# A change to a kernel

A Trainium2 kernel in Tile for eight cores. Each change is traced through the code before it is run; then its result is given, and at the end why.

## The reference

~~~python
import numpy as np
import jax
import jax.numpy as jnp
def _softmax(x, axis=-1):
    return jax.nn.softmax(x, axis=axis)
def _gelu(x):
    return jax.nn.gelu(x, approximate=True)
def _silu(x):
    return jax.nn.silu(x)
def _sigmoid(x):
    return jax.nn.sigmoid(x)
def _layernorm(x, axis=-1, eps=1e-05):
    m = jnp.mean(x, axis=axis, keepdims=True)
    v = jnp.var(x, axis=axis, keepdims=True)
    return (x - m) / jnp.sqrt(v + eps)
def _scatter_add(tgt, idx, src, axis=0):
    return tgt.at[idx].add(src)
def _segment_sum(src, seg, n):
    return jax.ops.segment_sum(src, seg, n)
kernel_name = 'mk_xattn_seq_d1_seqx_r4_30b351'
def setup_float32(seed: int=0):
    np.random.seed(seed)
    _w = jnp.asarray
    def _rec_inputs():
        import jax
        import jax.numpy as jnp
        _rk = jax.random.key(0)
        x = -0.0001233 + 1 * jax.random.normal(jax.random.fold_in(_rk, 1), (128, 128, 320), jnp.float32)
        _lenS = 128 - jax.random.randint(jax.random.fold_in(_rk, 7), (128,), 0, max(1, 128 // 4) + 1, jnp.int32)
        _lenS2 = 128 - jax.random.randint(jax.random.fold_in(_rk, 8), (128,), 0, max(1, 128 // 4) + 1, jnp.int32)
        _ctx_2048P = jax.random.normal(jax.random.fold_in(_rk, 11), (128, 16, 512), jnp.float32)
        _ctx_2048c = jax.random.dirichlet(jax.random.fold_in(_rk, 511), 0.3 * jnp.ones((16,), jnp.float32), (128, 128))
        _ctx_2048t = jnp.einsum('bsk,bkd->bsd', _ctx_2048c, _ctx_2048P)
        _ctx_2048t = _ctx_2048t * jax.lax.rsqrt(jnp.mean(jnp.square(_ctx_2048t)) + 1e-12) * 0.953939
        ctx_2048 = 0.00266749 + 0.998873 * (_ctx_2048t + 0.3 * jax.random.normal(jax.random.fold_in(_rk, 611), (128, 128, 512), jnp.float32))
        return (x, ctx_2048)
    x, ctx_2048 = _rec_inputs()
    def _L0_xattn_setup():
        import jax, jax.numpy as jnp
        import numpy as np
        B, S, C = (2, 1024, 320)
        CA = 512
        HEADS = 20
        HD = C // HEADS
        N_TXT, N_OBJ, N_OTH, N_IP = (77, 4, 4, 16)
        SCALE_OBJ = SCALE_OTH = SCALE_IP = 1.0
        RESCALE = 1.0
        def _heads(x):
            b, l, _ = x.shape
            return x.reshape(b, l, HEADS, HD).transpose(0, 2, 1, 3)
        def _merge(x):
            b, h, l, d = x.shape
            return x.transpose(0, 2, 1, 3).reshape(b, l, h * d)
        def _sdpa(q, k, v):
            scale = 1.0 / np.sqrt(HD).astype(np.float32)
            s = jnp.einsum('bhqd,bhkd->bhqk', q, k) * scale
            p = jax.nn.softmax(s, axis=-1)
            return jnp.einsum('bhqk,bhkd->bhqd', p, v)
        key = jax.random.key(0)
        ks = jax.random.split(key, 16)
        g = lambda k, shp, fan: jax.random.normal(k, shp, jnp.float32) / np.sqrt(fan).astype(np.float32)
        return {'hidden_states': jax.random.normal(ks[0], (B, S, C), jnp.float32), 'encoder_hidden_states': jax.random.normal(ks[1], (B, N_TXT + N_OBJ + N_OTH + N_IP, CA), jnp.float32), 'to_q_w': g(ks[2], (C, C), C), 'to_k_w': g(ks[3], (CA, C), CA), 'to_v_w': g(ks[4], (CA, C), CA), 'to_k_object_w': g(ks[5], (CA, C), CA), 'to_v_object_w': g(ks[6], (CA, C), CA), 'to_k_others_w': g(ks[7], (CA, C), CA), 'to_v_others_w': g(ks[8], (CA, C), CA), 'to_k_ip_w': g(ks[9], (CA, C), CA), 'to_v_ip_w': g(ks[10], (CA, C), CA), 'to_out_w': g(ks[11], (C, C), C), 'to_out_b': jnp.zeros((C,), jnp.float32)}
    _L0_xattn_all = _L0_xattn_setup()
    _L0_xattn_in = {k: v for k, v in _L0_xattn_all.items() if k in ('to_q_w', 'to_k_w', 'to_v_w', 'to_k_object_w', 'to_v_object_w', 'to_k_others_w', 'to_v_others_w', 'to_k_ip_w', 'to_v_ip_w', 'to_out_w', 'to_out_b')}
    del _L0_xattn_all
    return {'x': x, 'ctx_2048': ctx_2048, 'L0_xattn_to_q_w': _L0_xattn_in['to_q_w'], 'L0_xattn_to_k_w': _L0_xattn_in['to_k_w'], 'L0_xattn_to_v_w': _L0_xattn_in['to_v_w'], 'L0_xattn_to_k_object_w': _L0_xattn_in['to_k_object_w'], 'L0_xattn_to_v_object_w': _L0_xattn_in['to_v_object_w'], 'L0_xattn_to_k_others_w': _L0_xattn_in['to_k_others_w'], 'L0_xattn_to_v_others_w': _L0_xattn_in['to_v_others_w'], 'L0_xattn_to_k_ip_w': _L0_xattn_in['to_k_ip_w'], 'L0_xattn_to_v_ip_w': _L0_xattn_in['to_v_ip_w'], 'L0_xattn_to_out_w': _L0_xattn_in['to_out_w'], 'L0_xattn_to_out_b': _L0_xattn_in['to_out_b']}
def reference_float32(x, ctx_2048, L0_xattn_to_q_w, L0_xattn_to_k_w, L0_xattn_to_v_w, L0_xattn_to_k_object_w, L0_xattn_to_v_object_w, L0_xattn_to_k_others_w, L0_xattn_to_v_others_w, L0_xattn_to_k_ip_w, L0_xattn_to_v_ip_w, L0_xattn_to_out_w, L0_xattn_to_out_b):
    import jax
    import jax.numpy as jnp
    def _L0_xattn_ref(hidden_states, encoder_hidden_states, to_q_w, to_k_w, to_v_w, to_k_object_w, to_v_object_w, to_k_others_w, to_v_others_w, to_k_ip_w, to_v_ip_w, to_out_w, to_out_b):
        import jax, jax.numpy as jnp
        import numpy as np
        B, S, C = (2, 1024, 320)
        CA = 512
        HEADS = 20
        HD = C // HEADS
        N_TXT, N_OBJ, N_OTH, N_IP = (77, 4, 4, 16)
        SCALE_OBJ = SCALE_OTH = SCALE_IP = 1.0
        RESCALE = 1.0
        def _heads(x):
            b, l, _ = x.shape
            return x.reshape(b, l, HEADS, HD).transpose(0, 2, 1, 3)
        def _merge(x):
            b, h, l, d = x.shape
            return x.transpose(0, 2, 1, 3).reshape(b, l, h * d)
        def _sdpa(q, k, v):
            scale = 1.0 / np.sqrt(HD).astype(np.float32)
            s = jnp.einsum('bhqd,bhkd->bhqk', q, k) * scale
            p = jax.nn.softmax(s, axis=-1)
            return jnp.einsum('bhqk,bhkd->bhqd', p, v)
        residual = hidden_states
        end = N_TXT
        ehs_txt = encoder_hidden_states[:, :end]
        ehs_obj = encoder_hidden_states[:, end:end + N_OBJ]
        ehs_oth = encoder_hidden_states[:, end + N_OBJ:end + N_OBJ + N_OTH]
        ehs_ip = encoder_hidden_states[:, end + N_OBJ + N_OTH:]
        q = _heads(hidden_states @ to_q_w)
        h_txt = _sdpa(q, _heads(ehs_txt @ to_k_w), _heads(ehs_txt @ to_v_w))
        h_obj = _sdpa(q, _heads(ehs_obj @ to_k_object_w), _heads(ehs_obj @ to_v_object_w))
        h_oth = _sdpa(q, _heads(ehs_oth @ to_k_others_w), _heads(ehs_oth @ to_v_others_w))
        h_ip = _sdpa(q, _heads(ehs_ip @ to_k_ip_w), _heads(ehs_ip @ to_v_ip_w))
        out = _merge(h_txt) + SCALE_OBJ * _merge(h_obj) + SCALE_OTH * _merge(h_oth) + SCALE_IP * _merge(h_ip)
        out = out @ to_out_w + to_out_b
        out = (out + residual) / RESCALE
        return out
    x = _L0_xattn_ref(x, ctx_2048, L0_xattn_to_q_w, L0_xattn_to_k_w, L0_xattn_to_v_w, L0_xattn_to_k_object_w, L0_xattn_to_v_object_w, L0_xattn_to_k_others_w, L0_xattn_to_v_others_w, L0_xattn_to_k_ip_w, L0_xattn_to_v_ip_w, L0_xattn_to_out_w, L0_xattn_to_out_b)
    return x
_drawn_inputs = setup_float32
def setup_float32(seed=0):
    import zlib
    import numpy as np
    out = dict(_drawn_inputs(seed))
    spreads = {'L0_xattn_to_out_b': (0.0, 0.1)}
    factors = {}
    for name, (base, spread) in spreads.items():
        noise = np.random.default_rng([zlib.crc32(name.encode()), seed]).standard_normal(out[name].shape)
        drawn = base * np.exp(spread * noise) if base else spread * noise
        out[name] = jnp.asarray(drawn.astype(out[name].dtype))
    for name, factor in factors.items():
        out[name] = (out[name] * factor).astype(out[name].dtype)
    return out
def setup_inputs():
    return {k: jnp.asarray(v).astype(jnp.bfloat16) for k, v in setup_float32(0).items()}
def reference(**inputs):
    out = reference_float32(**{k: v.astype(jnp.float32) for k, v in inputs.items()})
    return jax.tree.map(lambda v: v.astype(jnp.bfloat16), out)
~~~

## The kernel

This version passes the check below.

~~~python
import contextlib
import itertools
from concourse import mybir, bass
from concourse.libnrt import get_dma_mask_from_physical, logical_to_physical_core_id, PhysicalAddress
from concourse.masks import make_identity
P = 128
BF = mybir.dt.bfloat16
F32 = mybir.dt.float32
AF = mybir.ActivationFunctionType
ALU = mybir.AluOpType
AX = mybir.AxisListType
NB, S, C, CA, H, D = 16, 128, 320, 512, 20, 16
SEGS = [(0, 0, 77, 0), (3, 85, 128, 77)]
NK = 120
PFX = "L0_xattn_to_"
WK = ["k_w", "k_object_w", "k_others_w", "k_ip_w"]
WV = ["v_w", "v_object_w", "v_others_w", "v_ip_w"]
NCHUNK = 8
PER = NB // NCHUNK
NLAND = 4
SEND = 17
BIG = 2.0 ** 90
PE_SUM, PE_RES = 6, 7
SPLIT = 5
TR, OP, LATE, EARLY = 13, 15, 8, 2
PTB = (3, 3, 3)
MANUAL = {mybir.EngineType.SP, mybir.EngineType.Pool}
def input_shard_spec():
    return {}
def kernel(tc, ins, outs):
    nc = tc.nc
    x, ctx = ins["x"], ins["ctx_2048"]
    out = outs[0]
    ov = out.rearrange("b q c -> q b c")
    w = {k[len(PFX):]: v for k, v in ins.items() if k.startswith(PFX)}
    NG = NB // 4
    keep = contextlib.ExitStack()
    const = keep.enter_context(tc.sbuf_pool(name="const", bufs=1))
    ps = keep.enter_context(tc.psum_pool(name="ps", bufs=2))
    with (
        keep,
        contextlib.ExitStack() as fast,
    ):
        big = fast.enter_context(tc.sbuf_pool(name="big", bufs=1))
        work = fast.enter_context(tc.sbuf_pool(name="work", bufs=2))
        wq = const.tile([P, 6, C], BF, name="wq")
        wkv = [const.tile([P, 4, 2 * C], BF, name=f"wkv{s}") for s in range(4)]
        wo = const.tile([P, 3, C], BF, name="wo")
        bias = const.tile([P, C], BF, name="bias")
        xTs = [big.tile([P, 5, 256], BF, name=f"xT{g}") for g in range(NG)]
        cTs = [big.tile([P, 4, 512], BF, name=f"cT{g}") for g in range(NG)]
        vaug = [big.tile([P, 4, 4, H, D + 1], BF, name=f"vaug{i}") for i in range(2)]
        st = [big.tile([P, 4, H, D + 1], BF, name=f"st{i}") for i in range(2)]
        wide = lambda j: PER * C + 2 * (j % NLAND == NLAND - 1)
        mine = [big.tile([P, wide(j)], BF, name=f"mine{j}") for j in range(NCHUNK)]
        land = [big.tile([P, 7, wide(j)], BF, name=f"land{j}") for j in range(NLAND)]
        ident = const.tile([P, P], BF, name="ident")
        mk = const.tile([P, 4], F32, name="mk")
        me = const.tile([P, 1], F32, name="me")
        mo = const.tile([P, 1], F32, name="mo")
        rsum = const.tile([P, 4 * H], F32, name="rsum")
        esum = const.tile([P, NB, 3], F32, name="esum")
        ones = const.tile([P, 1], BF, name="ones")
        spsum = ps.tile([P, 2, 512], F32, name="s", tag="s")
        pid = nc.sync.partition_id()
        def load_xT(g):
            src = x[bass.ds(pid * NB + 4 * g, 4)].rearrange("b (i t) c -> (b i) (t c)", t=2)
            nc.sync.dma_start_transpose(out=xTs[g][:], in_=src)
        def load_cT(g):
            nc.sync.dma_start_transpose(out=cTs[g][:], in_=ctx[bass.ds(pid * NB + 4 * g, 4)].rearrange("b s c -> (b s) c"))
        def load_xn(g):
            xn = work.tile([P, 4, C], BF, name="xn")
            nc.sync.dma_start(out=xn[:], in_=x[bass.ds(pid * NB + 4 * g, 4)].rearrange("b q c -> q b c"))
            return xn
        def load_k(eng, s):
            eng.dma_start(out=wkv[s][:, :, 0:C], in_=w[WK[s]].rearrange("(k p) c -> p k c", p=P))
        def load_v(eng, s):
            eng.dma_start(out=wkv[s][:, :, C:2 * C], in_=w[WV[s]].rearrange("(k p) c -> p k c", p=P))
        qw, ow = w["q_w"], w["out_w"]
        nc.scalar.dma_start(out=wq[:, 0:2, :], in_=qw[0:256].rearrange("(k p) c -> p k c", p=P))
        nc.scalar.dma_start(out=wq[0:64, 2, :], in_=qw[256:320])
        nc.scalar.dma_start(out=wq[64:128, 3, :], in_=qw[0:64])
        nc.scalar.dma_start(out=wq[:, 4:6, :], in_=qw[64:320].rearrange("(k p) c -> p k c", p=P))
        load_k(nc.scalar, 0)
        load_xT(0)
        cs = const.tile([NB, 8, CA], BF, name="cs")
        nc.sync.dma_start(out=cs[:], in_=ctx[bass.ds(pid * NB, NB), 77:85, :])
        load_cT(0)
        for i in (3, 1, 2):
            load_k(nc.sync, i)
        for i in (0, 3, 1, 2):
            load_v(nc.sync, i)
        load_xT(1)
        junk = const.tile([P, 512], BF, name="junk")
        nc.gpsimd.memset(junk[:], 0.0)
        nc.vector.memset(wq[64:128, 2, :], 0.0)
        nc.vector.memset(wq[0:64, 3, :], 0.0)
        nc.gpsimd.memset(mk[:], 1.0)
        nc.gpsimd.memset(rsum[:], 0.0)
        nc.gpsimd.memset(ones[:], 1.0)
        nc.gpsimd.memset(land[-1][:, :, PER * C:], 0.0)
        nc.gpsimd.memset(mine[-1][:, PER * C:], 0.0)
        nc.gpsimd.affine_select(out=mk[:], in_=mk[:], pattern=[[-32, 4]], compare_op=ALU.is_ge, fill=0.0, base=0, channel_multiplier=1)
        nc.gpsimd.affine_select(out=mk[:], in_=mk[:], pattern=[[32, 4]], compare_op=ALU.is_ge, fill=0.0, base=15, channel_multiplier=-1)
        nc.vector.tensor_reduce(out=me[:], in_=mk[:], axis=AX.X, op=ALU.add)
        nc.vector.tensor_scalar(mo[:], me[:], -1.0, 1.0, ALU.mult, ALU.add)
        make_identity(nc, ident[:])
        nc.vector.memset(vaug[0][:], 0.0)
        nc.vector.memset(st[0][:, :, :, D:D + 1], 1.0)
        nc.vector.memset(st[1][:, :, :, D:D + 1], 1.0)
        nc.gpsimd.memset(vaug[1][:], 0.0)
        def misc(shape, dt=F32):
            return ps.tile(shape, dt, name="m", tag="m")
        def proj(g, zs):
            xT, cT = xTs[g], cTs[g]
            if g not in res:
                q = work.tile([P, 5, 256], BF, name="q")
                ke = work.tile([P, 5, 256], BF, name="ke")
                ko = work.tile([P, 5, 256], BF, name="ko")
                kr = work.tile([P, 3, 512], BF, name="kr")
                res[g] = (q, ke, ko, vaug[g % 2], kr)
            q, ke, ko, va, kr = res[g]
            s1 = st[g % 2]
            nz = len(zs)
            nb, z0 = 2 * nz, zs[0]
            bsl = slice(z0, 4, 3 - nz)
            zsl = slice(z0, z0 + nz)
            csl = slice(128 * z0, 128 * (z0 + nz))
            def keys(t, row, a=0, b=NK):
                if isinstance(row, int):
                    return t[:, row, 0:256].rearrange("p (z s) -> p z s", z=2)[:, zsl, a:b]
                return t[:, row, 0:256].rearrange("p n (z s) -> p n z s", z=2)[:, :, zsl, a:b]
            ks = {0: [(0, 0), (1, 1), (2, 2)], 1: [(3, 2), (4, 3), (5, 4)]}
            cv = cT[:].rearrange("p k (b s) -> p k b s", b=4)
            xv = xT[:].rearrange("p k (b i) -> p k b i", b=4)
            def kvproj(col):
                pk = misc([P, nb, 128])
                for s, a, b, o in SEGS:
                    for k in range(4):
                        nc.tensor.matmul(pk[:, :, o:o + b - a], lhsT=wkv[s][:, k, col:col + 128], rhs=cv[:, k, bsl, a:b],
                                         start=k == 0, stop=k == 3)
                return pk
            def kvhalf(pk, i, col):
                for s, a, b, o in SEGS:
                    for k in range(4):
                        for n in range(2):
                            nc.tensor.matmul(pk[64 * n:64 * n + 64, i, :, o:o + b - a], lhsT=wkv[s][:, k, col:col + 64],
                                             rhs=cv[:, k, 2 * n + z0:2 * n + z0 + nz, a:b], start=k == 0, stop=k == 3)
            for m in range(2):
                pq = misc([P, 2, nb, 64])
                for par in range(2):
                    for n, (kw, kx) in enumerate(ks[par]):
                        nc.tensor.matmul(pq[:, par], lhsT=wq[:, kw, m * 128:m * 128 + 128], rhs=xv[:, kx, bsl, :], start=n == 0, stop=n == 2)
                qv = q[:, 2 * m:2 * m + 2, csl].rearrange("p n (b i t) -> p t (n b) i", b=nz, t=2) if nz == 2 else \
                    q[:, 2 * m:2 * m + 2, csl].rearrange("p n (i t) -> p t n i", t=2)
                nc.scalar.copy(qv, pq[:])
                yield
            pq = misc([P, 2, nz, 64])
            for par in range(2):
                for n, (kw, kx) in enumerate(ks[par]):
                    for h in range(2):
                        nc.tensor.matmul(pq[64 * h:64 * h + 64, par], lhsT=wq[:, kw, 256:320],
                                         rhs=xv[:, kx, 2 * h + z0:2 * h + z0 + nz, :], start=n == 0, stop=n == 2)
            nc.scalar.copy(q[:, 4, csl].rearrange("p (b i t) -> p t b i", b=nz, t=2), pq[:])
            yield
            for m in range(2):
                pk = kvproj(128 * m)
                pv_ = pk[:, :, 0:NK].rearrange("p (n b) s -> p n b s", n=2)
                nc.scalar.activation(keys(ke, slice(2 * m, 2 * m + 2)), pv_, AF.Copy, scale=me[:])
                nc.vector.tensor_scalar(keys(ko, slice(2 * m, 2 * m + 2)), pv_, mo[:], None, ALU.mult)
                for dst, src in ((ke, kes), (ko, kos)):
                    nc.gpsimd.tensor_copy(keys(dst, slice(2 * m, 2 * m + 2), NK, P), src[:, m, g, :, zsl, :])
                yield
            pk = misc([P, 2, nz, 128])
            kvhalf(pk, 0, 256)
            kvhalf(pk, 1, C)
            nc.scalar.activation(keys(ke, 4), pk[:, 0, :, 0:NK], AF.Copy, scale=me[:])
            nc.vector.tensor_scalar(keys(ko, 4), pk[:, 0, :, 0:NK], mo[:], None, ALU.mult)
            for dst, src in ((ke, kes), (ko, kos)):
                for n in range(2):
                    rr = slice(64 * n, 64 * n + 64)
                    nc.gpsimd.tensor_copy(keys(dst, 4, NK, P)[rr], src[rr, 2, g, n, zsl, :])
            nc.scalar.copy(keys(kr, 0), pk[:, 1, :, 0:NK])
            yield
            for m in range(2):
                pk = kvproj(384 + 128 * m)
                nc.scalar.copy(kr[:, 1 + m, :].rearrange("p (n z s) -> p n z s", n=2, z=2)[:, :, zsl, 0:NK],
                               pk[:, :, 0:NK].rearrange("p (n b) s -> p n b s", n=2))
                yield
            for z in zs:
                tv = misc([P, 5, 128], BF)
                nc.tensor.transpose(tv[0:NK, 0], kr[:, 0, z * 128:z * 128 + NK], ident[:])
                for n in range(2):
                    c0 = (2 * n + z) * 128
                    for m in range(2):
                        nc.tensor.transpose(tv[0:NK, 1 + 2 * n + m], kr[:, 1 + m, c0:c0 + NK], ident[:])
                nc.vector.tensor_copy(s1[0:NK, z:4:2, 0:4, 0:D], tv[0:NK, 0].rearrange("p (b h d) -> p b h d", b=2, d=D))
                nc.vector.tensor_copy(s1[0:NK, z:4:2, 4:H, 0:D], tv[0:NK, 1:5].rearrange("p (b m) (h d) -> p b (m h) d", b=2, d=D))
                if z == zs[-1]:
                    if zs[0] == 0:
                        for s in (1, 2):
                            nc.sync.dma_start(out=vaug[g % 2][NK + 4 * (s - 1):NK + 4 * s, :, s],
                                              in_=vdram[:, :, :].rearrange("(s t b) h d -> s t b h d", s=2, t=4)[s - 1, :, 4 * g:4 * g + 4])
                    for s, a, b, o in SEGS:
                        nc.sync.dma_start(out=va[o:o + b - a, bsl, s], in_=s1[o:o + b - a, bsl])
                yield
        kes = const.tile([P, 3, NG, 2, 2, 8], BF, name="kes")
        kos = const.tile([P, 3, NG, 2, 2, 8], BF, name="kos")
        vsp = const.tile([P, H, D + 1], BF, name="vsp")
        vdram = nc.dram_tensor("vdram", [P, H, D + 1], BF)
        def specials():
            csT = const.tile([P, 4, P], BF, name="csT")
            tc_ = misc([P, 4, 8, NB], BF)
            for k in range(4):
                for t in range(8):
                    nc.tensor.transpose(tc_[:, k, t], cs[:, t, 128 * k:128 * k + 128], ident[0:NB, 0:NB])
            nc.vector.tensor_copy(csT[:], tc_[:].rearrange("p k t b -> p k (t b)"))
            yield
            pk = misc([P, 3, 8, NB])
            for m in range(3):
                for i in range(2):
                    for k in range(4):
                        for n in ((0,) if m < 2 else (0, 1)):
                            rr = slice(0, 128) if m < 2 else slice(64 * n, 64 * n + 64)
                            nc.tensor.matmul(pk[rr, m, 4 * i:4 * i + 4], lhsT=wkv[1 + i][:, k, 128 * m:min(128 * m + 128, C)],
                                             rhs=csT[:, k, 64 * i:64 * i + 64], start=k == 0, stop=k == 3)
            for dst, msk in ((kes, me), (kos, mo)):
                nc.vector.tensor_scalar(dst[:].rearrange("p m g n z s -> p m (g n z) s"), pk[:].rearrange("p m s b -> p m b s"), msk[:], None, ALU.mult)
            yield
            pw = misc([P, C])
            for k in range(4):
                for i in range(2):
                    nc.tensor.matmul(pw[64 * i:64 * i + 64], lhsT=csT[:, k, 64 * i:64 * i + 64], rhs=wkv[1 + i][:, k, C:2 * C],
                                     start=k == 0, stop=k == 3)
            nc.vector.memset(vsp[:, :, D:D + 1], 1.0)
            nc.vector.tensor_copy(vsp[:, :, 0:D], pw[:].rearrange("p (h d) -> p h d", d=D))
            nc.sync.dma_start(out=vdram[:, :, :], in_=vsp[:])
            yield
        res, pts, xbs, ots, ons, tps = {}, {}, {}, {}, {}, {}
        def s_unit(t, u):
            g, p, n = t // 4, t // 2, t % 2
            z = p % 2
            b = z + 2 * n
            q, ke, ko, va, _ = res[g]
            if u == 1:
                return
            us = (2,) if u == 2 else (0, 1)
            w_ = 256 if u == 2 else 512
            sps = {v: ps.tile([P, 2, 512], F32, name="s", tag="s") for v in us}
            c0 = z * 128
            for m in ((2,) if u == 2 else (0, 1)):
                for e, kk in enumerate((ke, ko)):
                    for v in us:
                        for i in range(2):
                            r = 2 * (n if u == 2 else v) + i
                            rr = slice(32 * r, 32 * r + 32)
                            row = 4 if u == 2 else 2 * m + n
                            cc0 = (2 * (m % 2) + e) * 128
                            nc.tensor.matmul(sps[v][:, i, cc0:cc0 + 128], lhsT=kk[rr, row, c0:c0 + 128],
                                             rhs=q[rr, row, c0:c0 + 128], start=True, stop=True, tile_position=(32 * r, 0))
            for v in us:
                pt = work.tile([P, 2, w_], BF, name=f"pt{v}", bufs=PTB[v])
                nc.scalar.activation(pt[:], sps[v][:, :, 0:w_], AF.Exp, scale=0.25, accum_out=esum[:, t, v:v + 1])
                pts[t, v] = pt
        def pv(t, gi):
            g, p, n = t // 4, t // 2, t % 2
            b = p % 2 + 2 * n
            va = res[g][3]
            if gi == 0:
                ons[p, n] = (work.tile([P, 4, C], BF, name="on", bufs=4), work.tile([P, 4 * H], F32, name="rl", bufs=4))
            on, rl = ons[p, n]
            h0, nh = ((0, 7), (7, 7), (14, 6))[gi]
            tg = "m" if t >= NB - 2 and gi == 1 else "o"
            o = ps.tile([P, 7, 4, D + 1], F32, name=tg, tag=tg)
            for j in range(nh):
                h = h0 + j
                m, r, e = h // 8, (h % 8) // 2, h % 2
                pt = pts[t, 2 if m == 2 else r // 2]
                cc0 = (2 * (m % 2) + e) * 128
                nc.tensor.matmul(o[:, j], lhsT=pt[:, r % 2, cc0:cc0 + 128], rhs=va[:, b, :, h, :], start=True, stop=True)
            rv = rl[:, 4 * h0:4 * (h0 + nh)].rearrange("p (h s) -> p h s", s=4)
            nc.vector.reciprocal(rv, o[:, 0:nh, :, D])
            nc.vector.tensor_tensor(on[:].rearrange("p s (h d) -> p h s d", d=D)[:, h0:h0 + nh],
                                    o[:, 0:nh, :, 0:D], rv.unsqueeze(3).to_broadcast([P, nh, 4, D]), ALU.mult)
            if gi == 2 and t < NB - 1:
                nc.gpsimd.tensor_tensor(rsum[:], rsum[:], rl[:], ALU.add)
            elif gi == 2:
                tot = work.tile([P, 3], F32, name="tot", bufs=1)
                for i, part in enumerate((esum[:].rearrange("p b u -> p (b u)"), rsum[:], rl[:])):
                    nc.vector.tensor_reduce(out=tot[:, i:i + 1], in_=part, axis=AX.X, op=ALU.add)
                nc.vector.tensor_tensor(tot[:, 0:1], tot[:, 0:1], tot[:, 1:2], ALU.add)
                nc.vector.tensor_tensor(mine[-1][:, PER * C:PER * C + 1], tot[:, 0:1], tot[:, 2:3], ALU.add)
            if gi == 2 and p < PE_SUM:
                t2 = work.tile([P, 2, C], BF, name="t2")
                nc.gpsimd.tensor_tensor(t2[:], on[:, 0:2], on[:, 2:4], ALU.add)
                os_ = work.tile([P, 1, C], BF, name="os", bufs=4)
                nc.gpsimd.tensor_tensor(os_[:, 0], t2[:, 0], t2[:, 1], ALU.add)
                ons[p, n] = (os_, rl)
        def trans(p):
            ot = work.tile([P, 5, 128], BF, name="ot")
            tp = misc([P, 5, 128], BF)
            for n in range(2):
                src = ons[p, n][0]
                for m in range(2):
                    nc.tensor.transpose(tp[:, 2 * n + m], src[:, 0, m * 128:m * 128 + 128], ident[:])
                nc.tensor.transpose(tp[64 * n:64 * n + 64, 4], src[:, 0, 256:320], ident[:])
            nc.vector.tensor_copy(ot[:], tp[:])
            ots[p] = ot
        def trans_sum(p, n):
            if n == 0:
                ots[p] = work.tile([P, 5, 128], BF, name="ot")
            ot, src = ots[p], ons[p, n][0]
            tp = ps.tile([P, 4, 128], F32, name="s", tag="s")
            for m in range(3):
                w_ = 128 if m < 2 else 64
                dst = tp[:, m] if m < 2 else tp[64 * n:64 * n + 64, 2]
                for k in range(4):
                    nc.tensor.matmul(dst, lhsT=src[:, k, m * 128:m * 128 + w_], rhs=ident[:], start=k == 0, stop=k == 3)
            nc.scalar.copy(ot[:, 2 * n:2 * n + 2], tp[:, 0:2])
            nc.scalar.copy(ot[64 * n:64 * n + 64, 4], tp[64 * n:64 * n + 64, 2])
        def oproj(p, ns=(0, 1)):
            g, z = divmod(p, 2)
            ot = ots[p]
            if len(ns) == 2:
                pos = [misc([P, C]) for n in ns]
                for n in ns:
                    nc.tensor.matmul(pos[n][:], lhsT=ot[:, 2 * n], rhs=wo[:, 0], start=True, stop=False)
                    nc.tensor.matmul(pos[n][:], lhsT=ot[:, 2 * n + 1], rhs=wo[:, 1], start=False, stop=False)
                for n in ns:
                    rr = slice(64 * n, 64 * n + 64)
                    nc.tensor.matmul(pos[n][:], lhsT=ot[rr, 4], rhs=wo[rr, 2], start=False, stop=True)
                for n in ns:
                    nc.vector.tensor_tensor(mine[p][:, n * C:n * C + C], pos[n][:], xbs[g][1][:, z + 2 * n], ALU.add)
                return
            for n in ns:
                po = misc([P, C])
                rr = slice(64 * n, 64 * n + 64)
                if p >= PE_RES:
                    nc.tensor.matmul(po[:], lhsT=ident[:], rhs=xbs[g][0][:, z + 2 * n], start=True, stop=False)
                    nc.tensor.matmul(po[:], lhsT=ident[:], rhs=bias[:], start=False, stop=False)
                nc.tensor.matmul(po[:], lhsT=ot[:, 2 * n], rhs=wo[:, 0], start=p < PE_RES, stop=False)
                nc.tensor.matmul(po[:], lhsT=ot[:, 2 * n + 1], rhs=wo[:, 1], start=False, stop=False)
                nc.tensor.matmul(po[:], lhsT=ot[rr, 4], rhs=wo[rr, 2], start=False, stop=True)
                dst = mine[p][:, n * C:n * C + C]
                if p < PE_RES:
                    nc.vector.tensor_tensor(dst, po[:], xbs[g][1][:, z + 2 * n], ALU.add)
                else:
                    nc.scalar.copy(dst, po[:])
        def residual_load(g):
            xbs[g] = (load_xn(g), work.tile([P, 4, C], F32, name="xb"))
        def residual(g, z):
            xn, xb = xbs[g]
            nc.gpsimd.tensor_tensor(xb[:, z:z + 3:2], xn[:, z:z + 3:2], bias[:].unsqueeze(1).to_broadcast([P, 2, C]), ALU.add)
        def obatches(r, j):
            b0 = r * NB + 4 * (j // 2) + j % 2
            return ov[:, b0:b0 + 3:2, :]
        def oothers(j, n):
            return out.rearrange("(r b) q c -> q r b c", r=8)[:, 1:8, 4 * (j // 2) + j % 2 + 2 * n, :]
        ENG = [mybir.EngineType.Pool, mybir.EngineType.SP]
        units = [(j, n) for j in range(NCHUNK) for n in ((None,) if j < SPLIT else (0, 1))]
        first_half = sum(j < NLAND for j, n in units)
        def part(j, n):
            i = units.index((j, n))
            cols = slice(0, PER * C) if n is None else slice(n * C, n * C + C + 2 * n * (j == NCHUNK - 1))
            return i - first_half * (j >= NLAND), cols
        def own(j, ns=(0, 1)):
            sl = slice(ns[0], ns[-1] + 1)
            nc.sync.dma_start(out=obatches(0, j)[:, sl], in_=mine[j][:, 0:PER * C].rearrange("p (n c) -> p n c", c=C)[:, sl])
        def send(cc, j, first, n=None):
            k, cols = part(j, n)
            for arm in tc.SwitchCoreId(ENG, n=256):
                r = arm.logical % 8
                if r == 0:
                    if first:
                        cc.wait_entry_barrier(synchronizes=[])
                    if n is None:
                        own(j)
                else:
                    ph = logical_to_physical_core_id(arm.logical - r, arm.pa.node_id, trn_type="TRN2")
                    pa = PhysicalAddress.from_phys(ph)
                    mask = get_dma_mask_from_physical(arm.pa.phys, ph)
                    cc.remote_dma(land[j % NLAND][:, r - 1, cols], mine[j][:, cols], remote_sem=cc.sems[k],
                                  pid=pa.pnc, routing_id=pa.rid, dma_engine_mask=mask)
        def store(cc, j, n=None):
            k, cols = part(j, n)
            l = land[j % NLAND]
            for arm in tc.SwitchCoreId(ENG, n=256):
                if arm.logical % 8 == 0:
                    cc.wait_inc(cc.sems[k], 80, acquire=[l[:, :, cols]])
                    for i in range(2) if n is None else (n,):
                        nc.sync.dma_start(out=oothers(j, i), in_=l[:, :, i * C:i * C + C])
                    if n == 0 and j > SPLIT:
                        own(j - 1)
                    if n == 1 and j == NCHUNK - 1:
                        own(j, (0,))
                        own(j, (1,))
        NP = 2 * NG
        todo = {}
        def at(i, f, *a):
            todo.setdefault(i, []).append((f, a))
        for t in range(NB):
            b = 3 * t
            for u in range(3):
                at(b + u, s_unit, t, u)
                at(b + 3 + u, pv, t, u)
        for p in range(NP):
            b = 6 * p
            if p < PE_RES:
                at(b + 4, residual, p // 2, p % 2)
            if p < PE_SUM:
                early = EARLY * (p == PE_SUM - 1)
                at(b + TR - early, trans, p)
                at(b + OP - early, oproj, p)
            else:
                for n in range(2):
                    at(b + 3 * n + LATE, trans_sum, p, n)
                    at(b + 3 * n + LATE + 1, oproj, p, (n,))
        last = max(todo)
        sched = tc.manual_schedule(engines=MANUAL)
        sched.__enter__()
        def warm(n):
            for _ in range(n):
                nc.tensor.matmul(spsum[:, 0, :], lhsT=junk[:, 0:128], rhs=junk[:], start=True, stop=True)
        warm(14)
        spec = specials()
        for n, _ in enumerate(proj(0, (0,))):
            if n < 3:
                warm(4)
            if n in (1, 2, 6):
                next(spec)
            if n == 6:
                load_cT(1)
        nc.sync.dma_start(out=wo[:, 0:2, :], in_=ow[0:256].rearrange("(k p) c -> p k c", p=P))
        nc.sync.dma_start(out=wo[0:64, 2, :], in_=ow[256:320])
        nc.sync.dma_start(out=wo[64:128, 2, :], in_=ow[256:320])
        nc.sync.dma_start(out=bias[:], in_=w["out_b"][:].unsqueeze(0).to_broadcast([P, C]))
        def gather(cc, j, first):
            if j < SPLIT:
                i = 6 * j + (SEND if j < PE_SUM else LATE + 4)
                at(i, send, cc, j, first)
                at(i + (3 if j < SPLIT - 1 else 1), store, cc, j)
            else:
                for n in range(2):
                    i = 6 * j + (LATE + 1 + 3 * n if j >= PE_SUM else OP - EARLY)
                    at(i, send, cc, j, first, n)
                    at(i, store, cc, j, n)
        feed = iter(())
        def run(lo, hi):
            nonlocal feed
            for i in range(lo, hi):
                if i == 0:
                    feed = itertools.chain(proj(0, (1,)), proj(1, (0, 1)))
                if i == 12:
                    feed = proj(2, (0, 1))
                if i in (2, 6):
                    g = 2 + i // 6
                    load_xT(g)
                    load_cT(g)
                    residual_load(g - 2)
                if i == 24:
                    feed = itertools.chain(proj(3, (0,)), proj(3, (1,)))
                if i % 12 == 6 and 12 < i < 12 * NG - 12:
                    residual_load(i // 12 + 1)
                n = {0: 4, 1: 3, 2: 3}.get(i, 1) if i < 12 else 1
                for f, a in todo.get(i, ()):
                    f(*a)
                for _ in range(n):
                    next(feed, None)
        cut = 6 * (NLAND - 1) + SEND + 4
        assert cut <= 6 * NLAND + SEND
        run(0, 12)
        for g in range(NG):
            nc.gpsimd.tensor_copy(land[0][0:1, 0, g:g + 1], xTs[g][0:1, 4, 0:1])
            nc.gpsimd.tensor_copy(land[0][0:1, 0, 8 + g:9 + g], cTs[g][0:1, 3, 0:1])
        with tc.collective(replica_groups=[list(range(8))], shared_outs=[l[:] for l in land], sems=NLAND, alternate_barrier_sems=True) as cc:
            for j in range(NLAND):
                gather(cc, j, j == 0)
            run(12, cut)
        with tc.collective(replica_groups=[list(range(8))], shared_outs=[l[:] for l in land], sems=len(units) - first_half, alternate_barrier_sems=True) as cc:
            for j in range(NLAND, NCHUNK):
                gather(cc, j, j == NLAND)
            run(cut, last + 1)
        sched.__exit__(None, None, None)
        tsum = ps.tile([1, 8], F32, name="m", tag="m")
        nc.tensor.matmul(tsum[:, 0:1], lhsT=ones[:], rhs=mine[-1][:, PER * C:PER * C + 1], start=True, stop=True)
        nc.tensor.matmul(tsum[:, 1:8], lhsT=ones[:], rhs=land[-1][:, :, PER * C], start=True, stop=True)
        good = const.tile([1, 8], F32, name="good")
        fine = const.tile([1, 1], F32, name="fine")
        nc.vector.tensor_scalar(good[:], tsum[:], BIG, None, ALU.is_le)
        nc.vector.tensor_reduce(out=fine[:], in_=good[:], axis=AX.X, op=ALU.min)
        fine = nc.values_load(fine[:].bitcast(mybir.dt.int32), min_val=0, max_val=0x3F800000)
        fast.close()
        fb = keep.enter_context(tc.sbuf_pool(name="fb", bufs=1))
        with tc.If(fine == 0):
            exact(nc, tc, fb, ps, x, ctx, out, wq, wkv, wo, bias, ident, me, mo)
def exact(nc, tc, fb, ps, x, ctx, out, wq, wkv, wo, bias, ident, me, mo):
    segs = [(0, 77), (77, 81), (81, 85), (85, 128)]
    cm = fb.tile([P, 4, 4, P], BF, name="cm")
    nc.vector.memset(cm[:], 0.0)
    def misc(shape, dt=F32):
        return ps.tile(shape, dt, name="m", tag="m")
    with tc.For_i(0, 8 * NB) as b:
        xn = fb.tile([P, C], BF, name="xn")
        cn = fb.tile([P, CA], BF, name="cn")
        nc.sync.dma_start(out=xn[:], in_=x[bass.ds(b, 1)].rearrange("b q c -> q (b c)"))
        nc.sync.dma_start(out=cn[:], in_=ctx[bass.ds(b, 1)].rearrange("b s c -> s (b c)"))
        tp = misc([P, 8, P], BF)
        width = (P, P, C - 2 * P)
        for m, w_ in enumerate(width):
            nc.tensor.transpose(tp[0:w_, m], xn[:, P * m:P * m + w_], ident[:])
        for k in range(4):
            nc.tensor.transpose(tp[:, 3 + k], cn[:, P * k:P * k + P], ident[:])
        xT = fb.tile([P, 3, P], BF, name="xT")
        cT = fb.tile([P, 4, P], BF, name="cT")
        nc.vector.tensor_copy(xT[:, 0:2], tp[:, 0:2])
        nc.vector.tensor_copy(xT[0:64, 2], tp[0:64, 2])
        nc.vector.tensor_copy(cT[:], tp[:, 3:7])
        for s, (a, e) in enumerate(segs):
            nc.vector.tensor_copy(cm[:, s, :, a:e], cT[:, :, a:e])
        q = fb.tile([P, 3, P], BF, name="q")
        kk = [fb.tile([P, 3, P], BF, name=f"kk{i}") for i in range(2)]
        for m, w_ in enumerate(width):
            pq = misc([P, 2, P])
            for k, h_ in enumerate(width):
                nc.tensor.matmul(pq[0:w_, 0], lhsT=wq[0:h_, k, P * m:P * m + w_], rhs=xT[0:h_, k], start=k == 0, stop=k == 2)
            for s, (a, e) in enumerate(segs):
                for k in range(4):
                    nc.tensor.matmul(pq[0:w_, 1, a:e], lhsT=wkv[s][:, k, P * m:P * m + w_], rhs=cT[:, k, a:e], start=k == 0, stop=k == 3)
            nc.vector.tensor_copy(q[0:w_, m], pq[0:w_, 0])
            for i, msk in enumerate((me, mo)):
                nc.vector.tensor_scalar(kk[i][0:w_, m], pq[0:w_, 1], msk[0:w_], None, ALU.mult)
        pv = misc([P, C])
        for i, (s, k) in enumerate(itertools.product(range(4), range(4))):
            nc.tensor.matmul(pv[:], lhsT=cm[:, s, k], rhs=wkv[s][:, k, C:2 * C], start=i == 0, stop=i == 15)
        vn = fb.tile([P, C], BF, name="vn")
        nc.vector.tensor_copy(vn[:], pv[:])
        on = fb.tile([P, C], BF, name="on")
        for u, (ms, v) in enumerate((((0, 1), 0), ((0, 1), 1), ((2,), 0))):
            G = 2 * len(ms)
            sp = ps.tile([P, 2, 512], F32, name="s", tag="s")
            for m in ms:
                for e in range(2):
                    for i in range(2):
                        r = 2 * v + i
                        rr = slice(32 * r, 32 * r + 32)
                        c0 = (2 * (m % 2) + e) * P
                        nc.tensor.matmul(sp[:, i, c0:c0 + P], lhsT=q[rr, m], rhs=kk[e][rr, m], start=True, stop=True, tile_position=(32 * r, 0))
            sv = sp[:, :, 0:G * P].rearrange("p i (g k) -> p i g k", k=P)
            mx = fb.tile([P, 2, G, 4], F32, name=f"mx{u}")
            den = fb.tile([P, 2, G, 4], F32, name=f"den{u}")
            ex = fb.tile([P, 2, G, P], F32, name=f"ex{u}")
            pn = fb.tile([P, 2, G, P], BF, name=f"pn{u}")
            for s, (a, e) in enumerate(segs):
                nc.vector.tensor_reduce(out=mx[:, :, :, s], in_=sv[:, :, :, a:e], axis=AX.X, op=ALU.max)
                for i in range(2):
                    nc.vector.tensor_tensor(ex[:, i, :, a:e], sv[:, i, :, a:e], mx[:, i, :, s:s + 1].to_broadcast([P, G, e - a]), ALU.subtract)
            nc.scalar.activation(ex[:], ex[:], AF.Exp, scale=0.25)
            for s, (a, e) in enumerate(segs):
                nc.vector.tensor_reduce(out=den[:, :, :, s], in_=ex[:, :, :, a:e], axis=AX.X, op=ALU.add)
            nc.vector.reciprocal(den[:], den[:])
            for s, (a, e) in enumerate(segs):
                for i in range(2):
                    nc.vector.tensor_tensor(pn[:, i, :, a:e], ex[:, i, :, a:e], den[:, i, :, s:s + 1].to_broadcast([P, G, e - a]), ALU.mult)
            pt = ps.tile([P, 2 * G, P], BF, name="s", tag="s")
            for i in range(2):
                for h in range(G):
                    nc.tensor.transpose(pt[:, G * i + h], pn[:, i, h], ident[:])
            pb = fb.tile([P, 2 * G, P], BF, name=f"pb{u}")
            nc.vector.tensor_copy(pb[:], pt[:])
            po = misc([P, 2 * G, D])
            for i in range(2):
                for h in range(G):
                    head = 8 * ms[h // 2] + 2 * (2 * v + i) + h % 2
                    nc.tensor.matmul(po[:, G * i + h], lhsT=pb[:, G * i + h], rhs=vn[:, D * head:D * head + D], start=True, stop=True)
                    nc.vector.tensor_copy(on[:, D * head:D * head + D], po[:, G * i + h])
        tq = misc([P, 3, P], BF)
        oT = fb.tile([P, 3, P], BF, name="oT")
        for m, w_ in enumerate(width):
            nc.tensor.transpose(tq[0:w_, m], on[:, P * m:P * m + w_], ident[:])
            nc.vector.tensor_copy(oT[0:w_, m], tq[0:w_, m])
        py = misc([P, C])
        for k, h_ in enumerate(width):
            nc.tensor.matmul(py[:], lhsT=oT[0:h_, k], rhs=wo[0:h_, k], start=k == 0, stop=k == 2)
        xb = fb.tile([P, C], F32, name="xb")
        y = fb.tile([P, C], BF, name="y")
        nc.vector.tensor_tensor(xb[:], xn[:], bias[:], ALU.add)
        nc.vector.tensor_tensor(y[:], py[:], xb[:], ALU.add)
        nc.sync.dma_start(out=out[bass.ds(b, 1)].rearrange("b q c -> q (b c)"), in_=y[:])
~~~

## The check

Each version is built for the chip and then run in the instruction-level simulator with its race detector on. The run must end, and the outputs must be finite and agree with the reference within bounds. A version can fail by a data race, a semaphore race, a deadlock, NaN or inf, wrong values, a read of memory that it has not written, or a refusal by the build. The simulator fills memory that was never written with NaN and refuses most reads of bytes that still belong to an earlier tile. Tile gives a tile its slot at its first write; tiles of one tag take their slots in the order in which the code first writes them, while other ready work may be reordered; a deadlock over slots is found when the kernel is built. The race detector takes semaphore waits and drains, with what follows from them, as order. Queue order serves between TensorE's matmuls and transposes, except in the row-tile case below; on another engine it does not order a compute instruction's write after an earlier compute instruction's read, whatever the distance. It also counts as data races, when nothing orders them, two engines on one PSUM bank and 32-partition quadrant, reads included; two matmuls from different row tiles of one tiling mode into one bank and quadrant; and two Pool instructions in which different Q7 cores both read or both write the same 16 partitions, the cores being counted from each operand's start partition. A wait on an engine's compute instruction covers its earlier compute instructions. Most reads of SBUF or PSUM bytes last written under another tensor's name are refused, padding included.

## Change 1, to the kernel above

~~~diff
--- before.py
+++ after.py
@@ -346,6 +346,26 @@
                     nc.vector.tensor_tensor(dst, po[:], xbs[g][1][:, z + 2 * n], ALU.add)
                 else:
                     nc.scalar.copy(dst, po[:])
+        def last_batch():
+            p, n = NP - 1, 1
+            src = ons[p, n][0]
+            po = ps.tile([P, C], F32, name="o", tag="o")
+            nc.tensor.matmul(po[:], lhsT=ident[:], rhs=xbs[NG - 1][0][:, NB % 4 + 3], start=True, stop=False)
+            nc.tensor.matmul(po[:], lhsT=ident[:], rhs=bias[:], start=False, stop=False)
+            tp = ps.tile([P, 2, 512], F32, name="s", tag="s")
+            ot = [work.tile([P, 128], BF, name=f"lt{m}", bufs=1) for m in range(3)]
+            where = [(0, 0, 128), (1, 0, 128), (1, 128, 64)]
+            for m, (i, c0, w_) in enumerate(where):
+                for k in range(4):
+                    nc.tensor.matmul(tp[0:w_, i, c0:c0 + 128], lhsT=src[:, k, m * 128:m * 128 + w_], rhs=ident[:], start=k == 0, stop=k == 3)
+            nc.scalar.copy(ot[0][:], tp[:, 0, 0:128])
+            nc.scalar.copy(ot[1][:], tp[:, 1, 0:128])
+            nc.vector.tensor_copy(ot[2][0:64], tp[0:64, 1, 128:256])
+            for m, (i, c0, w_) in enumerate(where):
+                nc.tensor.matmul(po[:], lhsT=ot[m][0:w_], rhs=wo[0:w_, m], start=False, stop=m == 2)
+            half = C // 2
+            nc.scalar.copy(mine[p][:, C:C + half], po[:, 0:half])
+            nc.vector.tensor_copy(mine[p][:, C + half:2 * C], po[:, half:C])
         def residual_load(g):
             xbs[g] = (load_xn(g), work.tile([P, 4, C], F32, name="xb"))
         def residual(g, z):
@@ -413,8 +433,11 @@
                 at(b + OP - early, oproj, p)
             else:
                 for n in range(2):
-                    at(b + 3 * n + LATE, trans_sum, p, n)
-                    at(b + 3 * n + LATE + 1, oproj, p, (n,))
+                    if 2 * p + n == NB - 1:
+                        at(b + 3 * n + LATE, last_batch)
+                    else:
+                        at(b + 3 * n + LATE, trans_sum, p, n)
+                        at(b + 3 * n + LATE + 1, oproj, p, (n,))
         last = max(todo)
         sched = tc.manual_schedule(engines=MANUAL)
         sched.__enter__()
@@ -479,7 +502,7 @@
         with tc.collective(replica_groups=[list(range(8))], shared_outs=[l[:] for l in land], sems=len(units) - first_half, alternate_barrier_sems=True) as cc:
             for j in range(NLAND, NCHUNK):
                 gather(cc, j, j == NLAND)
-            run(cut, last + 1)
+            run(cut, max(todo) + 1)
         sched.__exit__(None, None, None)
         tsum = ps.tile([1, 8], F32, name="m", tag="m")
         nc.tensor.matmul(tsum[:, 0:1], lhsT=ones[:], rhs=mine[-1][:, PER * C:PER * C + 1], start=True, stop=True)
~~~

### Trace

1. Hunks in order.
   - Hunk 1 adds `last_batch()`. Its PSUM tiles are `po` (tag `o`, [128,320] F32) and `tp` (tag `s`, [128,2,512] F32). Its new SBUF tiles are `lt0`, `lt1`, `lt2` ([128,128] BF, `bufs=1`, pool `work`). It reads `ons[7,1][0]`, `xbs[3][0]`, `bias`, `ident`, `wo`, and writes `mine[7][:, 320:640]` from two engines.
   - Hunk 2 replaces `trans_sum(7,1)` and `oproj(7,(1,))` by one call at 42+3+8 = 53.
   - Hunk 3 changes the bound of the last `run` to `max(todo) + 1`.

2. Is any scheduled index dropped? `last = max(todo)` is now 53, where it was 54. `gather` for j=7, n=1 registers `send` and `store` at 42+8+1+3 = 54. Both `gather` loops run before `max(todo)` is evaluated in the call, so the bound is 55 and index 54 runs. The old bound would have lost them. `last` has no other reader.

3. Do the sources exist at 53? For t=15, `pv(15,2)` is at 45+3+2 = 50. With p=7 not below `PE_SUM` = 6, `ons[7,1]` stays `(on, rl)`, with `on` of shape [P,4,C], so `src[:, k, ...]` for k 0..3 is in range. `xbs[3]` comes from `residual_load(30//12+1)` = 3 at i=30. The index `NB % 4 + 3` is 16%4+3 = 3. The removed call used z+2n with z=1, n=1, also 3. The bias is added by the same `ident` matmul as in the old branch, so residual and bias each enter once.

4. Are the transposes right? For m=0 the output is `tp[0:128, 0, 0:128]`, for m=1 `tp[0:128, 1, 0:128]`, for m=2 `tp[0:64, 1, 128:256]`. Each is a four-matmul sum of src_k.T @ ident, giving channels by queries summed over the four segments. The Trainium skill's PSUM page says a start matmul clears the bits of the whole bank over the quadrants written. The m=2 start clears bank 1 bits on partitions 0..63, while m=1's data is there. That group has already issued its k=3 and takes no further addition, and the page says only bits are cleared, so the m=1 values survive.

5. Does the `po` group survive meanwhile? Its start matmul runs before the `tp` groups and it stays open. `po` has its own bank under tag `o`, while `tp` is two banks under tag `s`. No start lands in `po`'s bank until the last three matmuls, all `start=False`. The final one has K=64: `lhsT=ot[2][0:64]`, `rhs=wo[0:64, 2]`. Both operands start at partition 0. `wo[0:64, 2]` is loaded from `ow[256:320]`, and `ot[2][0:64]` is written by `nc.vector.tensor_copy(ot[2][0:64], ...)`. Its upper half is never read. There is only one 64-row tile position in this bank, so no pair of different row tiles of one mode arises.

6. Two engines on one bank is the obvious suspicion. `nc.scalar.copy(ot[1][:], tp[:, 1, 0:128])` and the vector copy of `tp[0:64, 1, 128:256]` share bank 1 on quadrants 0 and 1. `po[:, 0:half]` by scalar and `po[:, half:C]` by vector share one bank on all quadrants. Reads against reads would count as a collision. Neither pair is inside a critical section, and the manual schedule names only SP and Pool. Tile's bank tracker serializes any same-bank pair on two engines within a tensor. The two readers are therefore ordered, losing only the intended overlap. The same tracking orders the scalar read of bank 1 after the m=2 matmuls.

7. PSUM slots: tag `o` is sized by 7*4*17*4 = 1904 B, and 1280 B fits. The banks are s 2x2, m 2, o 2, making 8, unchanged. For t=15, gi=1 uses `m`, so the `o` sequence ends `pv(15,0)`, `pv(15,2)`, `po`. `po` needs the slot of `pv(15,0)`, whose readers are vector ops that need nothing from `last_batch`. `tp` follows `trans_sum(7,0)` at 50 in tag `s`, with two slots. The tile before that has finished readers too. `po` waiting on `tp` copies cannot block `tp`, since the tags differ. No cycle appears.

8. SBUF space looks tight, so bytes per partition are added, padded to 32.
   - const: wq 3840, wkv 20480, wo 1920, bias 640, ident 256, mk/me/mo 96, rsum 320, esum 192, ones 32, cs 8192, junk 1024, kes+kos 1536, vsp 704, csT 1024, good+fine 64. Sum 40320.
   - big: xT 10240, cT 16384, vaug 21760, st 5440, mine 6*1280+2*1312 = 10304, land 3*8960+8992 = 35872. Sum 100000.
   - work before: xn 5120, q/ke/ko 15360, kr 6144, pt0+pt1 12288, pt2 3072, on 10240, rl 1280, tot 32, t2 2560, os 2560, ot 2560, xb 10240. Sum 71456.
   - The new tiles add 3*256 = 768, so work is 72224.
   The total is 212544 against 208 KiB = 212992, leaving 448 B. The three tiles fit unless the builder's own constants exceed that; the printed lines show none of them. `fb` opens only after `fast.close()`.

9. Does the send cover both writers? At 54, `send` takes columns `slice(320, 642)` of `mine[7]`. The writers are scalar 320:480, vector 480:640, vector 640 in `pv(15,2)`, and the Pool memset for 640:642. All are traced before the send, and Tile orders the transfer after each writer. Manual order on SP and Pool fixes position only; semaphores stay generated. `own(7,(1,))` in `store(7, n=1)` reads 320:640 later still. Semaphore index and increment for that unit are unchanged.

10. Removed work: `trans_sum(7,1)` wrote `ot[64:128, 4]` and slots 2,3 of `ots[7]`. The only reader of those was `oproj(7,(1,))`, which is also gone. `oproj(7,(0,))` at 51 reads `ot[:, 0]`, `ot[:, 1]` and `ot[0:64, 4]`, written by `trans_sum(7,0)`. No read lost its writer.

11. Operand legality: vector and scalar read F32 PSUM and write BF SBUF. Each vector op has one PSUM input. Every matmul output stays within a bank, and the free size is 320 or 128. Rounding is as before: F32 sum, then BF for the projection operand.

12. Weighing: no certain fault was found. The riskiest access is the scalar/vector pair on `po`'s bank, closed by Tile's same-bank serialization. The second risk is the 448 B SBUF margin, closed by the sum in step 8 but exposed to hidden allocations. The forecast is that the version passes, with a build refusal over space the likeliest alternative.

Verdict before the run: it passes the check (chance of passing: 86 in 100).

### Result

The version passed the check.

## Why change 1 passed

A near version gave wrong values:

~~~text
AssertionError: relative error 2.597681e-01 > 2e-2
assert 0.2597681292400069 < 0.02
~~~

From that version to this one:

~~~diff
--- before.py
+++ after.py
@@ -503,5 +503,5 @@
             for j in range(NLAND, NCHUNK):
                 gather(cc, j, j == NLAND)
-            run(cut, last + 1)
+            run(cut, max(todo) + 1)
         sched.__exit__(None, None, None)
         tsum = ps.tile([1, 8], F32, name="m", tag="m")
~~~

The place most easily broken is the length of the schedule. `last = max(todo)` is taken before `gather` registers anything. With `oproj(7,(1,))` gone, its largest key is 53, from `last_batch`. `gather` then puts `send` and `store` for unit (7, 1) at 42 + 8 + 1 + 3 = 54. `run(cut, max(todo) + 1)` is evaluated after both gather loops, so index 54 is executed.

The near version differs only in `run(cut, last + 1)`, which stops after 53. That drops the transfers of unit (7, 1), the one store to `oothers(7, 1)`, which covers seven batches, and `own(j, (0,))` and `own(j, (1,))`, one batch each: 9 of 128 batches are never written. If those batches count as about zero, the relative error would be near sqrt(9/128) = 0.265. The message's 0.2598 is close to that, and the loop bound is the only line that differs. The overflow guard does not help, because column `PER * C` of `land[-1]`, the one it sums, stays at the zeros of its `memset`, likely leaving `exact` unused.

The rule comes from the code: the bound of the last `run` must lie above every key, those that `gather` registers included. The two-engine reads of one bank are kept apart by Tile's same-bank ordering, and the pass agrees.

On a chip. No chip run of this version is shown, and a pass in the simulator leaves that open.

The trace in hindsight. The forecast was right. Step 2 decided it: keys 53 and 54, with the bound read after both gather loops, and it named what the old bound would lose. Step 6 closed the bank risk on Tile's same-bank ordering within a tensor, and step 4 closed the cleared bits on a finished group. Step 8 recounts to 40320 + 100000 + 72224 = 212544 bytes, 448 below 212992. It rested on a guess that the builder reserves no more than that, and the successful build settles the doubt.

To carry over. When work in an index-driven schedule is moved or merged, recompute the largest key at the point where the loop bound is read, and check whether later registrations, such as sends and stores, lie beyond it.
